# Filler matmuls on TensorE around the attention start, the spectral (DFT) stage and the start of the second MLP

A Trainium2 kernel in raw Bass, reviewed for correctness before it was run.

## The reference

~~~python
import numpy as np
import jax
import jax.numpy as jnp
def _softmax(x, axis=-1):
    return jax.nn.softmax(x, axis=axis)
def _gelu(x):
    return jax.nn.gelu(x, approximate=True)
def _silu(x):
    return jax.nn.silu(x)
def _sigmoid(x):
    return jax.nn.sigmoid(x)
def _layernorm(x, axis=-1, eps=1e-05):
    m = jnp.mean(x, axis=axis, keepdims=True)
    v = jnp.var(x, axis=axis, keepdims=True)
    return (x - m) / jnp.sqrt(v + eps)
def _scatter_add(tgt, idx, src, axis=0):
    return tgt.at[idx].add(src)
def _segment_sum(src, seg, n):
    return jax.ops.segment_sum(src, seg, n)
kernel_name = 'mk_conv_seq_d2_conv_nhwc768_r4_295d19'
def setup_inputs(seed: int=0):
    np.random.seed(seed)
    _w = jnp.asarray
    def _rec_inputs():
        import jax
        import jax.numpy as jnp
        _gk = jax.random.key(seed)
        x = -0.0008768 + 1.001 * jax.random.normal(jax.random.fold_in(_gk, 1), (1, 48, 48, 192), jnp.float32)
        return x
    x = _rec_inputs()
    def _L0_conv_setup():
        import jax, jax.numpy as jnp
        import numpy as np
        NUM_HEADS = 12
        LN_EPS = 1e-05
        def layernorm(x, g, b):
            mu = jnp.mean(x, axis=-1, keepdims=True)
            var = jnp.var(x, axis=-1, keepdims=True)
            return (x - mu) * jax.lax.rsqrt(var + LN_EPS) * g + b
        def _block(x, qkv_w, qkv_b, proj_w, proj_b, rel_pos_h, rel_pos_w, ln1_g, ln1_b, ln2_g, ln2_b, mlp_w1, mlp_b1, mlp_w2, mlp_b2):
            B, H, W, C = x.shape
            nh = NUM_HEADS
            hd = C // nh
            scale = hd ** (-0.5)
            shortcut = x
            xn = layernorm(x, ln1_g, ln1_b)
            qkv = xn.reshape(B, H * W, C) @ qkv_w + qkv_b
            qkv = qkv.reshape(B, H * W, 3, nh, hd).transpose(2, 0, 3, 1, 4)
            qkv = qkv.reshape(3, B * nh, H * W, hd)
            q, k, v = (qkv[0], qkv[1], qkv[2])
            attn = jnp.einsum('bqc,bkc->bqk', q * scale, k)
            coords = jnp.arange(H)[:, None] - jnp.arange(H)[None, :] + (H - 1)
            Rh = rel_pos_h[coords]
            Rw = rel_pos_w[coords]
            r_q = q.reshape(B * nh, H, W, hd)
            rel_h = jnp.einsum('bhwc,hkc->bhwk', r_q, Rh)
            rel_w = jnp.einsum('bhwc,wkc->bhwk', r_q, Rw)
            attn = (attn.reshape(B * nh, H, W, H, W) + rel_h[:, :, :, :, None] + rel_w[:, :, :, None, :]).reshape(B * nh, H * W, H * W)
            attn = jax.nn.softmax(attn, axis=-1)
            out = jnp.einsum('bqk,bkc->bqc', attn, v)
            out = out.reshape(B, nh, H, W, hd).transpose(0, 2, 3, 1, 4).reshape(B, H, W, C)
            out = out @ proj_w + proj_b
            x = shortcut + out
            xn2 = layernorm(x, ln2_g, ln2_b)
            h = jax.nn.gelu(xn2 @ mlp_w1 + mlp_b1, approximate=False)
            return x + (h @ mlp_w2 + mlp_b2)
        key = jax.random.key(seed)
        ks = jax.random.split(key, 16)
        B, H, W, C = (1, 48, 48, 192)
        hd = C // NUM_HEADS
        mlp_dim = 4 * C
        L = 2 * H - 1
        s = 0.02
        return {'x': jax.random.normal(ks[0], (B, H, W, C), jnp.float32), 'qkv_w': jax.random.normal(ks[1], (C, 3 * C), jnp.float32) * s, 'qkv_b': jnp.zeros((3 * C,), jnp.float32), 'proj_w': jax.random.normal(ks[2], (C, C), jnp.float32) * s, 'proj_b': jnp.zeros((C,), jnp.float32), 'rel_pos_h': jax.random.normal(ks[3], (L, hd), jnp.float32) * s, 'rel_pos_w': jax.random.normal(ks[4], (L, hd), jnp.float32) * s, 'ln1_g': jnp.ones((C,), jnp.float32), 'ln1_b': jnp.zeros((C,), jnp.float32), 'ln2_g': jnp.ones((C,), jnp.float32), 'ln2_b': jnp.zeros((C,), jnp.float32), 'mlp_w1': jax.random.normal(ks[5], (C, mlp_dim), jnp.float32) * s, 'mlp_b1': jnp.zeros((mlp_dim,), jnp.float32), 'mlp_w2': jax.random.normal(ks[6], (mlp_dim, C), jnp.float32) * s, 'mlp_b2': jnp.zeros((C,), jnp.float32)}
    _L0_conv_all = _L0_conv_setup()
    _L0_conv_in = {k: v for k, v in _L0_conv_all.items() if k in ('qkv_w', 'qkv_b', 'proj_w', 'proj_b', 'rel_pos_h', 'rel_pos_w', 'ln1_g', 'ln1_b', 'ln2_g', 'ln2_b', 'mlp_w1', 'mlp_b1', 'mlp_w2', 'mlp_b2')}
    del _L0_conv_all
    def _L1_conv_setup():
        import jax, jax.numpy as jnp
        import numpy as np
        DIM = 192
        NB = 8
        BS = DIM // NB
        HID = 4 * DIM
        LAM = 0.01
        SCALE = 0.02
        def layernorm(x, g, b, eps=1e-05):
            m = x.mean(axis=-1, keepdims=True)
            v = ((x - m) ** 2).mean(axis=-1, keepdims=True)
            return (x - m) / jnp.sqrt(v + eps) * g + b
        def softshrink(x, lam):
            return jnp.sign(x) * jnp.maximum(jnp.abs(x) - lam, 0.0)
        def cmul_add(ar, ai, w, b):
            wr, wi = (w[..., 0], w[..., 1])
            outr = jnp.einsum('bxyki,kio->bxyko', ar, wr) - jnp.einsum('bxyki,kio->bxyko', ai, wi) + b[..., 0]
            outi = jnp.einsum('bxyki,kio->bxyko', ai, wr) + jnp.einsum('bxyki,kio->bxyko', ar, wi) + b[..., 1]
            return (outr, outi)
        def afno2d(x, w1, b1, w2, b2):
            bias = x
            B, H, W, C = x.shape
            Wf = W // 2 + 1
            total_modes = H // 2 + 1
            kept = int(total_modes * 1.0)
            xf = jnp.fft.rfft2(x.astype(jnp.float32), axes=(1, 2), norm='ortho')
            xf = xf.reshape(B, H, Wf, NB, BS)
            xs = xf[:, total_modes - kept:total_modes + kept, :kept]
            xr, xi = (jnp.real(xs), jnp.imag(xs))
            o1r, o1i = cmul_add(xr, xi, w1, b1)
            o1r, o1i = (jax.nn.relu(o1r), jax.nn.relu(o1i))
            o2r, o2i = cmul_add(o1r, o1i, w2, b2)
            o2r, o2i = (softshrink(o2r, LAM), softshrink(o2i, LAM))
            full = jnp.zeros((B, H, Wf, NB, BS), dtype=xf.dtype)
            full = full.at[:, total_modes - kept:total_modes + kept, :kept].set(o2r + 1j * o2i)
            out = jnp.fft.irfft2(full.reshape(B, H, Wf, C), s=(H, W), axes=(1, 2), norm='ortho')
            return out.astype(x.dtype) + bias
        key = jax.random.key(seed)
        ks = jax.random.split(key, 12)
        B, H, W = (2, 90, 45)
        x = jax.random.normal(ks[0], (B, H, W, DIM), dtype=jnp.float32)
        w1 = SCALE * jax.random.normal(ks[1], (NB, BS, BS, 2), dtype=jnp.float32)
        b1 = SCALE * jax.random.normal(ks[2], (NB, BS, 2), dtype=jnp.float32)
        w2 = SCALE * jax.random.normal(ks[3], (NB, BS, BS, 2), dtype=jnp.float32)
        b2 = SCALE * jax.random.normal(ks[4], (NB, BS, 2), dtype=jnp.float32)
        g1 = jnp.ones((DIM,), jnp.float32)
        be1 = jnp.zeros((DIM,), jnp.float32)
        g2 = jnp.ones((DIM,), jnp.float32)
        be2 = jnp.zeros((DIM,), jnp.float32)
        lim1 = 1.0 / np.sqrt(DIM)
        lim2 = 1.0 / np.sqrt(HID)
        fc1_w = jax.random.uniform(ks[5], (DIM, HID), jnp.float32, -lim1, lim1)
        fc1_b = jax.random.uniform(ks[6], (HID,), jnp.float32, -lim1, lim1)
        fc2_w = jax.random.uniform(ks[7], (HID, DIM), jnp.float32, -lim2, lim2)
        fc2_b = jax.random.uniform(ks[8], (DIM,), jnp.float32, -lim2, lim2)
        return {'x': x, 'g1': g1, 'be1': be1, 'g2': g2, 'be2': be2, 'w1': w1, 'b1': b1, 'w2': w2, 'b2': b2, 'fc1_w': fc1_w, 'fc1_b': fc1_b, 'fc2_w': fc2_w, 'fc2_b': fc2_b}
    _L1_conv_all = _L1_conv_setup()
    _L1_conv_in = {k: v for k, v in _L1_conv_all.items() if k in ('g1', 'be1', 'g2', 'be2', 'w1', 'b1', 'w2', 'b2', 'fc1_w', 'fc1_b', 'fc2_w', 'fc2_b')}
    del _L1_conv_all
    return {'x': x, 'L0_conv_qkv_w': _L0_conv_in['qkv_w'], 'L0_conv_qkv_b': _L0_conv_in['qkv_b'], 'L0_conv_proj_w': _L0_conv_in['proj_w'], 'L0_conv_proj_b': _L0_conv_in['proj_b'], 'L0_conv_rel_pos_h': _L0_conv_in['rel_pos_h'], 'L0_conv_rel_pos_w': _L0_conv_in['rel_pos_w'], 'L0_conv_ln1_g': _L0_conv_in['ln1_g'], 'L0_conv_ln1_b': _L0_conv_in['ln1_b'], 'L0_conv_ln2_g': _L0_conv_in['ln2_g'], 'L0_conv_ln2_b': _L0_conv_in['ln2_b'], 'L0_conv_mlp_w1': _L0_conv_in['mlp_w1'], 'L0_conv_mlp_b1': _L0_conv_in['mlp_b1'], 'L0_conv_mlp_w2': _L0_conv_in['mlp_w2'], 'L0_conv_mlp_b2': _L0_conv_in['mlp_b2'], 'L1_conv_g1': _L1_conv_in['g1'], 'L1_conv_be1': _L1_conv_in['be1'], 'L1_conv_g2': _L1_conv_in['g2'], 'L1_conv_be2': _L1_conv_in['be2'], 'L1_conv_w1': _L1_conv_in['w1'], 'L1_conv_b1': _L1_conv_in['b1'], 'L1_conv_w2': _L1_conv_in['w2'], 'L1_conv_b2': _L1_conv_in['b2'], 'L1_conv_fc1_w': _L1_conv_in['fc1_w'], 'L1_conv_fc1_b': _L1_conv_in['fc1_b'], 'L1_conv_fc2_w': _L1_conv_in['fc2_w'], 'L1_conv_fc2_b': _L1_conv_in['fc2_b']}
def reference(x, L0_conv_qkv_w, L0_conv_qkv_b, L0_conv_proj_w, L0_conv_proj_b, L0_conv_rel_pos_h, L0_conv_rel_pos_w, L0_conv_ln1_g, L0_conv_ln1_b, L0_conv_ln2_g, L0_conv_ln2_b, L0_conv_mlp_w1, L0_conv_mlp_b1, L0_conv_mlp_w2, L0_conv_mlp_b2, L1_conv_g1, L1_conv_be1, L1_conv_g2, L1_conv_be2, L1_conv_w1, L1_conv_b1, L1_conv_w2, L1_conv_b2, L1_conv_fc1_w, L1_conv_fc1_b, L1_conv_fc2_w, L1_conv_fc2_b):
    import jax
    import jax.numpy as jnp
    def _L0_conv_ref(x, qkv_w, qkv_b, proj_w, proj_b, rel_pos_h, rel_pos_w, ln1_g, ln1_b, ln2_g, ln2_b, mlp_w1, mlp_b1, mlp_w2, mlp_b2):
        import jax, jax.numpy as jnp
        import numpy as np
        NUM_HEADS = 12
        LN_EPS = 1e-05
        def layernorm(x, g, b):
            mu = jnp.mean(x, axis=-1, keepdims=True)
            var = jnp.var(x, axis=-1, keepdims=True)
            return (x - mu) * jax.lax.rsqrt(var + LN_EPS) * g + b
        def _block(x, qkv_w, qkv_b, proj_w, proj_b, rel_pos_h, rel_pos_w, ln1_g, ln1_b, ln2_g, ln2_b, mlp_w1, mlp_b1, mlp_w2, mlp_b2):
            B, H, W, C = x.shape
            nh = NUM_HEADS
            hd = C // nh
            scale = hd ** (-0.5)
            shortcut = x
            xn = layernorm(x, ln1_g, ln1_b)
            qkv = xn.reshape(B, H * W, C) @ qkv_w + qkv_b
            qkv = qkv.reshape(B, H * W, 3, nh, hd).transpose(2, 0, 3, 1, 4)
            qkv = qkv.reshape(3, B * nh, H * W, hd)
            q, k, v = (qkv[0], qkv[1], qkv[2])
            attn = jnp.einsum('bqc,bkc->bqk', q * scale, k)
            coords = jnp.arange(H)[:, None] - jnp.arange(H)[None, :] + (H - 1)
            Rh = rel_pos_h[coords]
            Rw = rel_pos_w[coords]
            r_q = q.reshape(B * nh, H, W, hd)
            rel_h = jnp.einsum('bhwc,hkc->bhwk', r_q, Rh)
            rel_w = jnp.einsum('bhwc,wkc->bhwk', r_q, Rw)
            attn = (attn.reshape(B * nh, H, W, H, W) + rel_h[:, :, :, :, None] + rel_w[:, :, :, None, :]).reshape(B * nh, H * W, H * W)
            attn = jax.nn.softmax(attn, axis=-1)
            out = jnp.einsum('bqk,bkc->bqc', attn, v)
            out = out.reshape(B, nh, H, W, hd).transpose(0, 2, 3, 1, 4).reshape(B, H, W, C)
            out = out @ proj_w + proj_b
            x = shortcut + out
            xn2 = layernorm(x, ln2_g, ln2_b)
            h = jax.nn.gelu(xn2 @ mlp_w1 + mlp_b1, approximate=False)
            return x + (h @ mlp_w2 + mlp_b2)
        return _block(x, qkv_w, qkv_b, proj_w, proj_b, rel_pos_h, rel_pos_w, ln1_g, ln1_b, ln2_g, ln2_b, mlp_w1, mlp_b1, mlp_w2, mlp_b2)
    def _L1_conv_ref(x, g1, be1, g2, be2, w1, b1, w2, b2, fc1_w, fc1_b, fc2_w, fc2_b):
        import jax, jax.numpy as jnp
        import numpy as np
        DIM = 192
        NB = 8
        BS = DIM // NB
        HID = 4 * DIM
        LAM = 0.01
        SCALE = 0.02
        def layernorm(x, g, b, eps=1e-05):
            m = x.mean(axis=-1, keepdims=True)
            v = ((x - m) ** 2).mean(axis=-1, keepdims=True)
            return (x - m) / jnp.sqrt(v + eps) * g + b
        def softshrink(x, lam):
            return jnp.sign(x) * jnp.maximum(jnp.abs(x) - lam, 0.0)
        def cmul_add(ar, ai, w, b):
            wr, wi = (w[..., 0], w[..., 1])
            outr = jnp.einsum('bxyki,kio->bxyko', ar, wr) - jnp.einsum('bxyki,kio->bxyko', ai, wi) + b[..., 0]
            outi = jnp.einsum('bxyki,kio->bxyko', ai, wr) + jnp.einsum('bxyki,kio->bxyko', ar, wi) + b[..., 1]
            return (outr, outi)
        def afno2d(x, w1, b1, w2, b2):
            bias = x
            B, H, W, C = x.shape
            Wf = W // 2 + 1
            total_modes = H // 2 + 1
            kept = int(total_modes * 1.0)
            xf = jnp.fft.rfft2(x.astype(jnp.float32), axes=(1, 2), norm='ortho')
            xf = xf.reshape(B, H, Wf, NB, BS)
            xs = xf[:, total_modes - kept:total_modes + kept, :kept]
            xr, xi = (jnp.real(xs), jnp.imag(xs))
            o1r, o1i = cmul_add(xr, xi, w1, b1)
            o1r, o1i = (jax.nn.relu(o1r), jax.nn.relu(o1i))
            o2r, o2i = cmul_add(o1r, o1i, w2, b2)
            o2r, o2i = (softshrink(o2r, LAM), softshrink(o2i, LAM))
            full = jnp.zeros((B, H, Wf, NB, BS), dtype=xf.dtype)
            full = full.at[:, total_modes - kept:total_modes + kept, :kept].set(o2r + 1j * o2i)
            out = jnp.fft.irfft2(full.reshape(B, H, Wf, C), s=(H, W), axes=(1, 2), norm='ortho')
            return out.astype(x.dtype) + bias
        residual = x
        h = layernorm(x, g1, be1)
        h = afno2d(h, w1, b1, w2, b2)
        h = h + residual
        residual = h
        m = layernorm(h, g2, be2)
        m = jax.nn.gelu(m @ fc1_w + fc1_b, approximate=False) @ fc2_w + fc2_b
        return m + residual
    def _gn(v, G=32, eps=1e-05):
        B_, H_, W_, C_ = v.shape
        g = v.reshape(B_, H_, W_, G, C_ // G)
        m = jnp.mean(g, axis=(1, 2, 4), keepdims=True)
        s = jnp.var(g, axis=(1, 2, 4), keepdims=True)
        return ((g - m) / jnp.sqrt(s + eps)).reshape(v.shape)
    def _ln_c(v, eps=1e-06):
        m = jnp.mean(v, axis=-1, keepdims=True)
        s = jnp.var(v, axis=-1, keepdims=True)
        return (v - m) / jnp.sqrt(s + eps)
    def _ln_t(v, eps=1e-05):
        m = jnp.mean(v, axis=-1, keepdims=True)
        s = jnp.var(v, axis=-1, keepdims=True)
        return (v - m) / jnp.sqrt(s + eps)
    def _to_tokens(v):
        B_, H_, W_, C_ = v.shape
        return v.reshape(B_, H_ * W_, C_)
    def _from_tokens(t, like):
        return t.reshape(like.shape)
    x = _L0_conv_ref(x, L0_conv_qkv_w, L0_conv_qkv_b, L0_conv_proj_w, L0_conv_proj_b, L0_conv_rel_pos_h, L0_conv_rel_pos_w, L0_conv_ln1_g, L0_conv_ln1_b, L0_conv_ln2_g, L0_conv_ln2_b, L0_conv_mlp_w1, L0_conv_mlp_b1, L0_conv_mlp_w2, L0_conv_mlp_b2)
    x = _L1_conv_ref(x, L1_conv_g1, L1_conv_be1, L1_conv_g2, L1_conv_be2, L1_conv_w1, L1_conv_b1, L1_conv_w2, L1_conv_b2, L1_conv_fc1_w, L1_conv_fc1_b, L1_conv_fc2_w, L1_conv_fc2_b)
    return x
_drawn_inputs = setup_inputs
def setup_inputs(seed=0):
    import zlib
    import numpy as np
    out = dict(_drawn_inputs(seed))
    spreads = {'L0_conv_qkv_b': (0.0, 0.281),
     'L0_conv_proj_b': (0.0, 0.1),
     'L0_conv_ln1_g': (1.0, 0.6),
     'L0_conv_ln1_b': (0.0, 0.8),
     'L0_conv_ln2_g': (1.0, 0.6),
     'L0_conv_ln2_b': (0.0, 0.8),
     'L0_conv_mlp_b1': (0.0, 0.28),
     'L0_conv_mlp_b2': (0.0, 0.1),
     'L1_conv_g1': (1.0, 0.2),
     'L1_conv_be1': (0.0, 0.1),
     'L1_conv_g2': (1.0, 0.6),
     'L1_conv_be2': (0.0, 0.8)}
    factors = {'L0_conv_qkv_w': 7.229,
     'L0_conv_rel_pos_h': 8.0,
     'L0_conv_rel_pos_w': 8.0,
     'L1_conv_w1': 8.0,
     'L1_conv_b1': 8.0,
     'L1_conv_w2': 8.0,
     'L1_conv_b2': 6.074,
     'L1_conv_fc1_b': 7.341,
     'L1_conv_fc2_b': 5.241}
    for name, (base, spread) in spreads.items():
        noise = np.random.default_rng([zlib.crc32(name.encode()), seed]).standard_normal(out[name].shape)
        drawn = base * np.exp(spread * noise) if base else spread * noise
        out[name] = jnp.asarray(drawn.astype(out[name].dtype))
    for name, factor in factors.items():
        out[name] = (out[name] * factor).astype(out[name].dtype)
    return out
~~~

## The kernel before

This version passed the check below.

Parts that the change does not touch are left out, as marked.

~~~python
from contextlib import ExitStack
import concourse.bass as bass
from concourse import mybir
F32 = mybir.dt.float32
F16 = mybir.dt.float16
ALU = mybir.AluOpType
ACT = mybir.ActivationFunctionType
AX = mybir.AxisListType.X
ds = bass.ds
S = 48
N = S * S
C = 192
C2 = C // 2
NH = 12
HD = C // NH
SCALE = HD ** -0.5
T = 96
NT = N // T
CT = 4
NC = NT // CT
CW = CT * T
HID = 4 * C
HM = HID // 128
KT = N // 128
QW = 2 * CW
NQ = N // QW
STEPS = NQ * KT
GS = STEPS // NQ
MP = 5
MW = 464
GT = KT // NQ
GU = GT * MP
LEAD = 15
H3 = 3
OR = 6
OT = S // OR
KF = S // 2 + 1
NB = 8
BS = C // NB
R3 = S // 3
NV = 9
QR = 3 * HD + 4 * R3
LAM = 0.01
KG = 5
G = KF // KG
EPS = 1e-5
WS = 256.0
def chunks(eng, body):
# ... lines 49 to 52 left out
    body(NC - 1, False)
def wait_used(eng, sem, count):
    if not (isinstance(count, int) and count <= 0):
        eng.wait_ge(sem, count)
def norm_chunk(dve, nc, src, stats, mv, rstd, dst, sem, n, dst_free, beside_root=lambda: None):
    dve.nop(nofuse=True)
# ... lines 59 to 78 left out
def build(nc, d, out):
    ctx = ExitStack()
    with ctx:
        def sb(name, shape, dt=F32, where=ctx):
            return where.enter_context(nc.sbuf_tensor(name, shape, dt))
        def sem(name):
            return ctx.enter_context(nc.semaphore(name))
        def norm_sems(name):
            return {k: sem(f"{name}_{k}") for k in ("stats", "mean", "var", "rstd", "out")}
        kq_d = nc.dram_tensor("kq_d", (2, 2, C, N), F16).ap()
        qw_d = nc.dram_tensor("qw_d", (2, C, N), F16).ap()
        rel_d = nc.dram_tensor("rel_d", (2, NH, S, 2, N), F16).ap()
        m_d = nc.dram_tensor("m_d", (2, QW), F16).ap()
        u1_d = nc.dram_tensor("u1_d", (S, 2, KF, C), F32).ap()
        u2_d = nc.dram_tensor("u2_d", (S, 2, KF, C), F32).ap()
# ... lines 94 to 133 left out
        with ExitStack() as r:
            x1 = sb("x1", [T, NT, C], F32, r)
            xnt_all = sb("xnt_all", [C2, NC, 2, 2, CW], F16, r)
            r3 = sb("r3", [T, NT, C], F32, r)
        qc, kc = (sb(n, [128, 2, N], F16) for n in ("qc", "kc"))
        qv = sb("qv", [128, 2, NV, QW], F16)
        ka = sb("ka", [128, 2, N], F16)
# ... lines 141 to 158 left out
        h1 = sb("h1", [T, CT, C])
        hid = sb("hid", [128, HM, 2, CW], F16)
        u_sb = sb("u_sb", [4 * KF, CT, C])
        w_up.append(sb("w_up1", [C2, 2, 2, HID], F16))
# ... lines 163 to 169 left out
        ps = ctx.enter_context(nc.psum_tensor("ps", [128, 8, 512], F32))
# ... lines 171 to 266 left out
        NCONST = [0]
        FIRST = 16 * 5
# ... lines 269 to 296 left out
        ALL_CONSTS = 16 * (1 + 4 + 2 + 5 + 3 + 1 + 2 + 2 * NB)
        assert GU * 6 == 2 * GS * 5
        GROUP_K = LEAD % 5 + 5
        STORES = (16 * 4, 16 * 2)
# ... lines 301 to 323 left out
        U_HEAD = len(flat(1))
        U_ALL = len(before) + len(flat(0)) + (NH - 2) * U_HEAD + len(flat(NH - 1)) + 1
        PAIRS = STEPS // 2
# ... lines 327 to 330 left out
        FREE_BANK = 2
        M_STEP = 13
# ... lines 333 to 338 left out
        RING = 3
        assert U_HEAD % RING == 0 and MW * (MP - 1) < N <= MW * MP <= 512 * MP
        POOL_TILES = 4
        AT_SLOT, PROJECT_SLOT, NORM_SLOT = 64, 72, 92
# ... lines 343 to 351 left out
        def _(sp):
# ... lines 353 to 397 left out
            def load_c(n, p, step=None):
                parts = [(qc[0:HD, p, :], kq_d[1, 0:1, ds(n * HD, HD), :]),
                         (kc[0:HD, p, :], kq_d[0, 0:1, ds(n * HD, HD), :])]
                for ab in range(2):
                    parts.append((qc[HD + ab * S:HD + (ab + 1) * S, p, :], rel_d[ab, ds(n, 1), :, 0, :]))
# ... lines 403 to 413 left out
            def load_qv(n, q, b, step=None):
# ... lines 415 to 427 left out
                for i, (dst, src) in enumerate(parts):
                    if step is not None:
                        wait_used(sp, s_ps, step + i)
                    sp.dma_start(dst, src).then_inc(qv_in[b], 16)
            def m_through_dram(n, p, q, count):
                b = (p + q) % 2
                sp.wait_ge(unit_ok, count)
                sp.dma_start(m_d[b].rearrange("(k t) -> k t", t=128), mneg[:, :]).then_inc(m_out, 16)
                sp.wait_ge(m_out, 16 * (n * NQ + q + 1))
# ... lines 437 to 463 left out
            for s in range(4):
                if s == 3:
                    sp.wait_ge(q_out[0], 2 * STORES[0])
                    for p in range(2):
                        sp.dma_start(kc[HD:HD + 2 * S, p, :], d["c_onehot_c"]).then_inc(onehot_in[1], 16)
                    sp.wait_ge(q_out[1], STORES[1])
                    load_c(0, 0)
# ... lines 471 to 549 left out
        def _(pool):
# ... lines 551 to 603 left out
            def lo_of_hidden(c, sems, tiles=range(HM)):
                for m in tiles:
                    pool.wait_ge(sems["hi"], c * HM + m + 1)
                    nc.gpsimd.tensor_tensor(hid[:, m, 1, :], hid_f[:, m, :], hid[:, m, 0, :],
                                            ALU.subtract).then_inc(sems["lo"], 1)
            def residual(c):
# ... lines 610 to 647 left out
        def _(act):
# ... lines 649 to 703 left out
            def attn_chunk(c):
                wait_used(act, at_ps, c)
                nc.scalar.activation(at_c[:, :, :], attn[:, ds(c * CT, CT), :], ACT.Copy).then_inc(at_ok, 1)
            def attn_transposed(c, bank=4):
                act.wait_ge(at_ps, c + 1)
                wait_used(act, pr_ps, c)
                nc.scalar.activation(at_t[:, :, :], ps[0:C2, bank:bank + 2, 0:CW], ACT.Copy).then_inc(att_ok, 1)
            def norm_transposed(c, i, ps_sem, done, bank=4):
                act.wait_ge(ps_sem, c + 1)
                wait_used(act, x_lo, c + i * NC)
                for k in range(2):
                    nc.scalar.activation(xnt_f[:, k, :], ps[0:C2, bank + k, 0:CW], ACT.Identity,
                                         bias=shift[1 + i][:, k:k + 1], scale=gain[1 + i][:, k:k + 1])\
                      .then_inc(done, 1)
# ... lines 718 to 755 left out
            nc.scalar.activation(f_wn[:, :, :], f_w[:, 0, :, 1, :], ACT.Copy, scale=-1.0).then_inc(fw_neg, 1)
            period(NH - 2, 0)
            period(NH - 1, 1)
            out_group(NH - 1, 1, NQ - 1)
            def gelus(c, i, sems, between):
                wait_used(act, sems["lo"], c * HM)
                def hi(m):
                    act.wait_ge(sems["act"], c * HM + m + 1)
                    nc.scalar.activation(hid[:, m, 0, :], hid_f[:, m, :], ACT.Copy).then_inc(sems["hi"], 1)
                for m in range(HM):
                    if m == 2:
                        between()
                    act.wait_ge(sems["up_ps"], c * HM + m + 1)
                    nc.scalar.activation(hid_f[:, m, :], ps[:, m % 2, 0:CW], ACT.Gelu,
                                         bias=b_up[i][:, m:m + 1], scale=1 / WS).then_inc(sems["act"], 1)
                    if m == 1:
                        wait_used(act, sems["dn_ps"], c)
                    if m > 0:
                        hi(m - 1)
                hi(HM - 1)
            def spectrum(c):
                act.wait_ge(fw_ps, c + 1)
                wait_used(act, u_out, 16 * c)
                nc.scalar.activation(u_sb[:, :, :].rearrange("p (a b) c -> p a (b c)", a=2),
                                     ps[0:4 * KF, 6:8, 0:2 * C], ACT.Copy).then_inc(u_ok, 1)
            def block0(c, more):
                if more:
                    if is_at(c, 1):
                        act.wait_ge(unit_ok, U_ALL)
                    attn_chunk(c + 1)
                gelus(c, 0, up0, lambda: attn_transposed(c + 1) if more else None)
                if not is_at(c, 0):
                    spectrum(c - 1)
                if more:
                    norm_transposed(c + 1, 0, t2_ps, xn2_ok)
            chunks(act, block0)
            spectrum(NC - 1)
            def f_transformed(g):
                act.wait_ge(fh_ps, g + 1)
                wait_used(act, f1_ps, g)
                nc.scalar.activation(f_x[:, :, :, :, :].rearrange("p a k r h -> p a (k r h)"),
                                     ps[0:C2, 0:2, 0:KG * 2 * S], ACT.Copy).then_inc(fx_ok, 1)
            def f_inverse(g):
                act.wait_ge(fi_ps, g + 1)
                wait_used(act, fu_out, 32 * g)
                nc.scalar.activation(f_u[:, 0:4, :].rearrange("p (a b) c -> p a (b c)", a=2),
                                     ps[0:2 * S, 4:6, 0:2 * C], ACT.Copy)
                nc.scalar.activation(f_u[:, 4, :], ps[0:2 * S, 6, 0:C], ACT.Copy).then_inc(fu_ok, 1)
            f_transformed(0)
            for g in range(G):
                act.wait_ge(f1_ps, g + 1)
                wait_used(act, f2_ps, g)
                for k in range(2):
                    for r in range(2):
                        ins = nc.scalar.activation(
                            f_a[:, k, :, r, :],
                            ps[0:C2, 2 + k, r * KG * S:(r + 1) * KG * S].rearrange("p (k h) -> p k h", h=S),
                            ACT.Relu, bias=f_b1[:, r, k:k + 1])
                ins.then_inc(fa_ok, 1)
                if g > 0:
                    f_inverse(g - 1)
                if g + 1 < G:
                    f_transformed(g + 1)
            f_inverse(G - 1)
            def block1(c, more):
                gelus(c, 1, up1, lambda: None)
                if more:
                    norm_transposed(c + 1, 1, t4_ps, xn4_ok)
            norm_transposed(0, 1, t4_ps, xn4_ok)
            chunks(act, block1)
        @block.tensor
        def _(pe):
            def mm(o, l, r, start=True, stop=True):
                return nc.tensor.matmul(o, l, r, start=start, stop=stop)
            def mm_quarters(bank, w, l, r):
                for c in range(0, 128, 32):
                    ins = nc.tensor.matmul(ps[c:c + 32, bank, 0:w], l[:, c:c + 32], r, start=True, stop=True,
                                           tile_position=(0, c))
                return ins
            def transposes(src, bank):
                for k in range(2):
                    for t in range(CT):
                        ins = nc.tensor.transpose(ps[0:C2, bank + k, t * T:(t + 1) * T],
                                                  src[:, t, k * C2:(k + 1) * C2], ident[0:T, 0:T])
                return ins
            pe.wait_ge(first_in, FIRST)
            def transpose_chunk(c):
                pe.wait_ge(ln1["out"], c + 1)
                wait_used(pe, xnt_ok, 2 * c)
                transposes(xh2[c % 2], 0).then_inc(t1_ps, 1)
            transpose_chunk(0)
            pe.wait_ge(ones_row, 1)
            pe.wait_ge(wk_ok, 1)
            for c in range(NC):
                if c + 1 < NC:
                    transpose_chunk(c + 1)
                pe.wait_ge(xnt_ok, 2 * c + 2)
                for i in range(4):
                    wait_used(pe, kq_lo, 4 * (c - 1) + i + 1)
                    col = (C if i < 2 else 0) + (i % 2) * C2
                    xn = (xnk if i < 2 else xnt)[c % 2]
                    mm(ps[0:C2, 2 + i, 0:CW], w_qkv[0:C2, 0, col:col + C2], xn[0:C2, 0, :], stop=False)
                    mm(ps[0:C2, 2 + i, 0:CW], w_qkv[:, 1, col:col + C2], xn[:, 1, :],
                       start=False).then_inc(kq_ps, 1)
                wait_used(pe, v_ok, 3 * c)
                xk = xnk[c % 2]
                for j in range(3):
                    o = ps[:, 6 + j // 2, (j % 2) * C:(j % 2 + 1) * C]
                    mm(o, xk[0:C2, 0, j * 128:(j + 1) * 128], w_qkv[0:C2, 0, 2 * C:3 * C], stop=False)
                    ins = mm(o, xk[:, 1, j * 128:(j + 1) * 128], w_qkv[:, 1, 2 * C:3 * C], start=False)
                ins.then_inc(v_ps, 1)
            pe.wait_ge(stat_done, 4)
            pe.wait_ge(v_ok, 3 * NC)
            pe.wait_ge(kq_lo, 4 * NC)
            def op_tile(s, i):
                g, tile = s // 2, s * OT + i
                if tile >= 4:
                    pe.wait_ge(op_lo, tile - 3)
                for j in range(OR):
                    r, bank = OR * i + j, ps[0:2 * S, 2 * (i % 4) + j // 3, 0:9 * S]
                    if s % 2 == 0:
                        x = q96[0][:, g, :, r * S:(r + 1) * S]
                        o = bank.rearrange("p (n y) -> p n y", n=H3)[:, :, (j % 3) * S:(j % 3 + 1) * S]
                    else:
                        x = q96[1][:, g, :, :].rearrange("p i (b w h) -> p (i b) w h", b=NC, w=S)[:, :, r, :]
                        o = bank.rearrange("p (y x z) -> p y x z", y=3, z=8)[:, j % 3, :, :]
                    ins = mm(o, stat[s % 2][:, r, :], x)
                ins.then_inc(op_ps, 1)
            for s in range(4):
                for i in range(OT):
                    if s == 0:
                        pe.wait_ge(qh_in[(OR * (i + 1) - 1) // 16], 48)
                    elif s == 1 and i == 0:
                        pe.wait_ge(qw_in, 48 * NC // 2)
                    op_tile(s, i)
            pe.wait_ge(op_lo, 4 * OT)
            pe.wait_ge(onehot_in[1], 32)
            def ring_unit(n, p, unit, count, slot):
                kind, group, k = unit
                other = group // NQ % 2 if group > 0 else 0
                hp, q = (p + other) % 2, group % NQ
                if kind == "max" and q == 0 and k == 0:
                    pe.wait_ge(c_in[hp], 64 * ((n // 2) + 1 + (p if other else 0)))
                if not (isinstance(count, int) and count < RING):
                    ends = is_at(n, NH - 1) and kind == "out" and group > 0
                    pe.wait_ge(unit_ok, count - (0 if ends else RING - 1))
                if kind == "max":
                    qt, w = q * GT + k // MP, k % MP * MW
                    end = min(w + MW, N)
                    mm_quarters(slot, end - w, qc[0:HD + 2 * S, hp, qt * 128:(qt + 1) * 128],
                                kc[0:HD + 2 * S, hp, w:end]).then_inc(unit_ps, 1)
                elif kind == "mt":
                    pe.wait_ge(mx_red, n * NQ + group + 1)
                    nc.tensor.matmul(ps[0:GT, slot, 0:128], mx[:, q * GT:(q + 1) * GT], ident[:, :],
                                     start=True, stop=True, tile_position=(0, 0)).then_inc(unit_ps, 1)
                else:
                    pe.wait_ge(o_ok, n * NQ + group + 1)
                    for t in range(CT):
                        for c in range(0, T, 32):
                            ins = nc.tensor.matmul(ps[c:c + 32, slot, t * 2 * (HD + 1):(t + 1) * 2 * (HD + 1)],
                                                   o_sb[:, (NQ * p + group) % 2, t * T + c:t * T + c + 32],
                                                   sel[:, :, :].rearrange("p h c -> p (h c)"), start=True,
                                                   stop=True, tile_position=(0, c))
                    ins.then_inc(unit_ps, 1)
            def attn_transposed(c, bank=4):
                pe.wait_ge(at_ok, c + 1)
                wait_used(pe, xn2_ok, 2 * c)
                transposes(at_c, bank).then_inc(at_ps, 1)
            def project(c, bank=6):
                pe.wait_ge(att_ok, c + 1)
                for t in range(CT):
                    for k in range(2):
                        ins = mm(ps[0:T, bank + t // 2, (t % 2) * C:(t % 2 + 1) * C],
                                 at_t[:, k, t * T:(t + 1) * T], w_proj[:, k, :], start=(k == 0), stop=(k == 1))
                ins.then_inc(pr_ps, 1)
            def norm_transposed(c, norm, done, bank=4):
                pe.wait_ge(norm["out"], c + 1)
                transposes(xh2[0], bank).then_inc(done, 1)
            for u, unit in enumerate(before):
                ring_unit(0, 0, unit, u, u % RING)
            pe.wait_ge(v_one, 1)
            pe.wait_ge(onehot_in[0], 160)
            pe.wait_ge(sel_in, 16)
            def scores(n, p, s, j):
                k0, q = (s % GS) * 128, s // GS
                if j == 0 and (s >= 2 or not is_at(n, 0)):
                    pe.wait_ge(p_ok, n * STEPS + s - 1)
                v = (2 - s % GS // 6) * 3 + 2 - s % 3
                if s % GS == 0 and j == 0:
                    pe.wait_ge(qv_in[(p + q) % 2], 160 * (3 * (n // 2) + (3 * p + q) // 2 + 1))
                ins = mm_quarters(3 + 2 * (s % 2) + j, CW, ka[0:QR + 1, p, k0:k0 + 128],
                                  qv[0:QR + 1, (p + q) % 2, v, j * CW:(j + 1) * CW])
                if j == 1:
                    ins.then_inc(s_ps, 1)
            def values(n, p, s):
                q = s // GS
                pe.wait_ge(p_ok, n * STEPS + s + 2)
                if s % GS == 0 and not (is_at(n, 0) and q == 0):
                    pe.wait_ge(o_ok, n * NQ + q)
                for e in range(2):
                    for j in range(2):
                        r = 32 * (2 * e + j)
                        ins = nc.tensor.matmul(ps[r:r + 32, 7, 0:CW], v_ext[:, p, (s + e) % GS, :],
                                               prob[:, s4(p, s + e), j * CW:(j + 1) * CW],
                                               start=(s % GS == 0), stop=(s % GS == GS - 2),
                                               tile_position=(0, r))
                ins.then_inc(pv_ps, 1)
            def period(n, p):
                at, u = units_of(n), 0
                pe.wait_ge(k_in[p], 48 * ((n // 2) + 1))
                def slot_units(x):
                    nonlocal u
                    if is_at(n, NH - 1):
                        if x == AT_SLOT:
                            pe.wait_ge(unit_ok, units_before(n) + u)
                            attn_transposed(0, 0)
                        if x == PROJECT_SLOT:
                            project(0, 0)
                        if x == NORM_SLOT:
                            pe.wait_ge(x1_ok, 1)
                            norm_transposed(0, ln2, t2_ps, 0)
                    for unit in at[x]:
                        ring_unit(n, p, unit, units_before(n) + u, ring_slot(n, p, u))
                        u += 1
                for s in range(0, STEPS, 2):
                    scores(n, p, s, 0)
                    scores(n, p, s, 1)
                    slot_units(2 * s)
                    scores(n, p, s + 1, 0)
                    slot_units(2 * s + 1)
                    scores(n, p, s + 1, 1)
                    slot_units(2 * s + 2)
                    if s == 0 and not is_at(n, 0):
                        values(n - 1, 1 - p, STEPS - 2)
                    if s == 0:
                        pe.wait_ge(v_in, n + 1)
                    else:
                        values(n, p, s - 2)
                    slot_units(2 * s + 3)
            period(0, 0)
            period(1, 1)
            for i in range(1, NH // 2 - 1):
                period(2 * i, 0)
                period(2 * i + 1, 1)
            wait_consts(pe)
            period(NH - 2, 0)
            period(NH - 1, 1)
            values(NH - 1, 1, STEPS - 2)
            def up(c, i, sems, before_tile):
                x = chunk_of(xnt_all, c)
                def hi_products(m):
                    wait_used(pe, sems["act"], c * HM + m - 1 if m > 1 or not is_at(c, 0) else 0)
                    for k in range(2):
                        for part in range(2):
                            mm(ps[:, m % 2, 0:CW], w_up[i][:, k, part, m * 128:(m + 1) * 128], x[:, k, 0, :],
                               start=(k == 0 and part == 0), stop=False)
                def lo_products(m):
                    for k in range(2):
                        ins = mm(ps[:, m % 2, 0:CW], w_up[i][:, k, 0, m * 128:(m + 1) * 128], x[:, k, 1, :],
                                 start=False, stop=(k == 1))
                    ins.then_inc(sems["up_ps"], 1)
                pe.wait_ge(x_hi, i * NC + c + 1)
                hi_products(0)
                hi_products(1)
                pe.wait_ge(x_lo, i * NC + c + 1)
                lo_products(0)
                lo_products(1)
                for m in range(2, HM):
                    if m in before_tile:
                        before_tile[m]()
                    hi_products(m)
                    lo_products(m)
            def down(c, i, sems, half_way):
                def hi_products(t, tiles):
                    for m in tiles:
                        for part in range(2):
                            mm(down_tile(t), hid[:, m, 0, t * T:(t + 1) * T], w_dn[i][:, part, m, :],
                               start=(m == 0 and part == 0), stop=False)
                def lo_products(t):
                    for m in range(HM):
                        ins = mm(down_tile(t), hid[:, m, 1, t * T:(t + 1) * T], w_dn[i][:, 0, m, :],
                                 start=False, stop=(m == HM - 1))
                    return ins
                def down_tile(t):
                    return ps[0:T, 2 + t // 2, (t % 2) * C:(t % 2 + 1) * C]
                pe.wait_ge(sems["hi"], (c + 1) * HM - 1)
                wait_used(pe, sems["sum"], c)
                for t in (0, 2):
                    hi_products(t, range(HM - 1))
                pe.wait_ge(sems["hi"], (c + 1) * HM)
                for t in (0, 2):
                    hi_products(t, range(HM - 1, HM))
                pe.wait_ge(sems["lo"], (c + 1) * HM)
                for t in (0, 2):
                    lo_products(t)
                half_way()
                for t in (1, 3):
                    hi_products(t, range(HM))
                    ins = lo_products(t)
                ins.then_inc(sems["dn_ps"], 1)
            def dft(c):
                pe.wait_ge(h1_ok, c + 1)
                for j in range(2):
                    ins = mm(ps[0:4 * KF, 6 + j, 0:2 * C], dft_w[:, :],
                             h1[:, 2 * j:2 * j + 2, :].rearrange("p t c -> p (t c)"))
                ins.then_inc(fw_ps, 1)
            def block0(c, more):
                def project_next():
                    if is_at(c, 0):
                        ring_unit(NH - 1, 1, ("out", NQ - 1, 0), U_ALL - 1, FREE_BANK)
                    wait_used(pe, u_ok, c - 1)
                    project(c + 1)
                up(c, 0, up0, {2: lambda: attn_transposed(c + 1), 4: project_next} if more else {})
                if is_at(c, 0):
                    pe.wait_ge(unit_ok, U_ALL)
                else:
                    if more:
                        pe.wait_ge(x1_ok, c + 2)
                    else:
                        pe.wait_ge(u_ok, c - 1)
                    dft(c - 1)
                down(c, 0, up0, lambda: norm_transposed(c + 1, ln2, t2_ps) if more else None)
            pe.wait_ge(w_pair, 4)
            chunks(pe, block0)
            pe.wait_ge(u_ok, NC - 1)
            dft(NC - 1)
            def transform(g):
                pe.wait_ge(f_in_ok[g % 2], 32 * (g // 2 + 1))
                wait_used(pe, fx_ok, g)
                for k in range(2):
                    for f in range(KG):
                        ins = mm(ps[0:C2, k, f * 2 * S:(f + 1) * 2 * S], f_in[:, g % 2, f, k * C2:(k + 1) * C2],
                                 dft_h[:, 0, :])
                ins.then_inc(fh_ps, 1)
            def layer1(g):
                pe.wait_ge(fx_ok, g + 1)
                wait_used(pe, fa_ok, g)
                for k in range(2):
                    for r in range(2):
                        o = ps[0:C2, 2 + k, r * KG * S:(r + 1) * KG * S].rearrange("p (k h) -> p k h", h=S)
                        w_r, w_i = f_w[:, 0, k, 0, :], f_w[:, 0, k, 1, :]
                        mm(o, w_r, f_x[:, k, :, r, :], stop=False)
                        ins = mm(o, f_wn[:, k, :] if r == 0 else w_i, f_x[:, k, :, 1 - r, :], start=False)
                ins.then_inc(f1_ps, 1)
            def layer2(g):
                pe.wait_ge(fr_ok, g + 1)
                wait_used(pe, fu_ok, g)
                for f in range(KG):
                    for k in range(2):
                        o = ps[0:2 * S, 4 + f // 2, (f % 2) * C + k * C2:(f % 2) * C + (k + 1) * C2]
                        mm(o, f_a[:, k, f, :, :].rearrange("p r h -> p (r h)"), f_w[:, 1, k, 0, :], stop=False)
                        ins = mm(o, f_r[:, k, f, :, :].rearrange("p r h -> p (r h)"), f_w[:, 1, k, 1, :],
                                 start=False)
                ins.then_inc(f2_ps, 1)
            def inverse(g):
                pe.wait_ge(fo_ok, g + 1)
                for j in range(-(-KG // 2)):
                    w = min(2, KG - 2 * j)
                    ins = mm(ps[0:2 * S, 4 + j, 0:w * C], dft_h[:, 1, :],
                             f_o[:, 2 * j:2 * j + w, :].rearrange("p f c -> p (f c)"))
                ins.then_inc(fi_ps, 1)
            pe.wait_ge(fw_neg, 1)
            pe.wait_ge(up0["sum"], NC)
            pe.wait_ge(u_ok, NC)
            transform(0)
            for g in range(G):
                layer1(g)
                if g > 0:
                    inverse(g - 1)
                if g + 1 < G:
                    transform(g + 1)
                layer2(g)
            inverse(G - 1)
            def inverse_w(c):
                pe.wait_ge(u2_in, 16 * (c + 1))
                wait_used(pe, x3_ok, c)
                for j in range(2):
                    ins = mm(ps[0:T, 6 + j, 0:2 * C], idft_w[:, :],
                             u_sb[:, 2 * j:2 * j + 2, :].rearrange("p t c -> p (t c)"))
                ins.then_inc(iw_ps, 1)
            def block1(c, more):
                up(c, 1, up1, {2: lambda: inverse_w(c + 1)} if more else {})
                down(c, 1, up1, lambda: norm_transposed(c + 1, ln4, t4_ps) if more else None)
            pe.wait_ge(fu_ok, G)
            inverse_w(0)
            norm_transposed(0, ln4, t4_ps)
            chunks(pe, block1)
        @block.vector
        def _(dve):
            def norm1(c):
                dve.wait_ge(x_in[c % 2], 16 * (c // 2 + 1))
                norm_chunk(dve, nc, xin2[c % 2], stats, mv, rstd, xh2[c % 2], ln1, c,
                           lambda: wait_used(dve, t1_ps, c - 1))
            norm1(0)
            norm1(1)
            def table_parts(i):
                dve.wait_ge(rel_h16, i + 1)
                dve.wait_ge(halves, 1)
                nc.vector.scalar_tensor_tensor(out=rel_hi[i][:, :, :], in0=rel_hi[i][:, :, :],
                                               scalar=mask[:, 2:3], in1=rel[i][:, :, :],
                                               op0=ALU.mult, op1=ALU.add).then_inc(rel_pair, 1)
            for c in range(NC):
                if c + 2 < NC:
                    norm1(c + 2)
                if c < 2:
                    table_parts(c)
                for i in range(4):
                    dve.wait_ge(kq_hi, 4 * c + i + 1)
                    lo, hi, x = khl[:, c % 2, i, 1, :], khl[:, c % 2, i, 0, :], ps[0:C2, 2 + i, 0:CW]
                    nc.vector.tensor_tensor(lo, x, hi, ALU.subtract).then_inc(kq_lo, 1)
                dve.wait_ge(v_ps, c + 1)
                for j in range(3):
                    nc.vector.tensor_copy(v_all[:, :, ds(c * 3 + j, 1), :].rearrange("p n o c -> p n (o c)"),
                                          ps[:, 6 + j // 2, (j % 2) * C:(j % 2 + 1) * C]
                                          .rearrange("p (n c) -> p n c", c=HD)).then_inc(v_ok, 1)
            for p in range(2):
                dve.wait_ge(kq_out[p], 64 * NC // 2)
            dve.wait_ge(stat_done, 4)
            for s in range(4):
                if s >= 2:
                    dve.wait_ge(q_out[s % 2], STORES[s % 2])
                for i in range(OT):
                    dve.wait_ge(op_hi, s * OT + i + 1)
                    (out_hi, out_lo), x = operand_tiles(s, i)
                    nc.vector.tensor_tensor(out_lo, x, out_hi, ALU.subtract).then_inc(op_lo, 1)
            def lo_of_input(c, i):
                dve.wait_ge(x_hi, i * NC + c + 1)
                x = chunk_of(xnt_all, c)
                nc.vector.tensor_tensor(x[:, :, 1, :], xnt_f[:, :, :], x[:, :, 0, :], ALU.subtract).then_inc(x_lo, 1)
            def projected(c, bank=6):
                dve.wait_ge(pr_ps, c + 1)
                dve.wait_ge(xb_ok, c + 1)
                x1_c = x1[:, ds(c * CT, CT), :]
                nc.vector.tensor_tensor(x1_c.rearrange("p (a b) c -> p a (b c)", a=2), ps[0:T, bank:bank + 2, 0:2 * C],
                                        xb[:, :, :].rearrange("p (a b) c -> p a (b c)", a=2),
                                        ALU.add).then_inc(x1_ok, 1)
                dve.wait_ge(x1_ok, c + 1)
                norm_chunk(dve, nc, x1_c, stats, mv, rstd, xh2[0], ln2, c,
                           lambda: wait_used(dve, t2_ps, c))
            def ring_unit(n, p, unit, count, slot):
                kind, group, k = unit
                q = group % NQ
                dve.wait_ge(unit_ps, count + 1)
                if kind == "max":
                    if k == 0:
                        wait_used(dve, mx_red, 0 if is_at(n, 0) and group < NQ else n * NQ + group - 2)
                    nc.vector.tensor_reduce(mx_p[:, q * GT + k // MP, k % MP:k % MP + 1], ps[:, slot, 0:min(MW, N - k % MP * MW)], AX,
                                            ALU.max).then_inc(unit_ok, 1)
                    if k == GU - 1:
                        dve.wait_ge(unit_ok, count + 1)
                        nc.vector.tensor_reduce(mx[:, q * GT:(q + 1) * GT], mx_p[:, q * GT:(q + 1) * GT, :], AX,
                                                ALU.max).then_inc(mx_red, 1)
                elif kind == "mt":
                    if not (is_at(n, 0) and group == 0):
                        dve.wait_ge(m_out, 16 * (n * NQ + group))
                    nc.vector.tensor_scalar(mneg[:, :], ps[0:GT, slot, 0:128], -1.0, None,
                                            ALU.mult).then_inc(unit_ok, 1)
                else:
                    o = ps[0:T, slot, 0:2 * CT * (HD + 1)].rearrange("p (t h c) -> p h t c", h=2, c=HD + 1)
                    r = rden[:, :].rearrange("p (h t) -> p h t", h=2)
                    head = n - 1 if group < 0 else n
                    dve.wait_ge(unit_ok, count)
                    nc.vector.reciprocal(r, o[:, :, :, HD]).then_inc(den_ok, 1)
                    dve.wait_ge(den_ok, n * NQ + group + 1)
                    a = attn[:, 2 * CT * q:2 * CT * (q + 1), ds(head * HD, HD)]
                    nc.vector.tensor_tensor(a.rearrange("p (h t) c -> p h t c", h=2), o[:, :, :, 0:HD],
# ... lines 1222 to 1280 left out
            def lo_of_hidden(c, tiles):
                for m in tiles:
                    dve.wait_ge(up1["hi"], c * HM + m + 1)
                    nc.vector.tensor_tensor(hid[:, m, 1, :], hid_f[:, m, :], hid[:, m, 0, :],
                                            ALU.subtract).then_inc(up1["lo"], 1)
            def inverse(c, beside_root):
# ... lines 1287 to 1305 left out
_FLAT = ("L0_conv_qkv_w", "L0_conv_proj_w", "L0_conv_proj_b", "L0_conv_ln1_g", "L0_conv_ln1_b", "L0_conv_ln2_g",
# ... lines 1307 to 1353 left out
def kernel(**inputs):
# ... lines 1355 to 1371 left out
    d = {k: nc.dram_tensor(f"in_{k}", a.shape, mybir.dt.from_np(a.dtype), kind="ExternalInput").ap()
         for k, a in arrays.items()}
    out = nc.dram_tensor("out_0", (N, C), F32, kind="ExternalOutput").ap()
# ... lines 1375 to 1378 left out
~~~

## The change

TensorE sits idle where it waits for other engines: before the first attention period, around the forward and inverse DFT stages, and before the second MLP. A new helper, `stay_awake`, issues a tuned number of throwaway matmuls in those gaps, so that the array's clock gate does not fall back to half rate before the next real burst. Each filler reads resident fp16 data as both operands and writes a PSUM bank that is idle at that point. The next real matmul group in that bank starts with `start=True` and overwrites the result.

~~~diff
--- before.py
+++ after.py
@@ -831,8 +831,11 @@
                 for c in range(0, 128, 32):
                     ins = nc.tensor.matmul(ps[c:c + 32, bank, 0:w], l[:, c:c + 32], r, start=True, stop=True,
                                            tile_position=(0, c))
                 return ins
+            def stay_awake(count, bank, x):
+                for _ in range(count):
+                    mm(ps[:, bank, 0:CW], x[:, 0:128], x[:, 0:CW])
             def transposes(src, bank):
                 for k in range(2):
                     for t in range(CT):
                         ins = nc.tensor.transpose(ps[0:C2, bank + k, t * T:(t + 1) * T],
@@ -991,8 +994,9 @@
                         pe.wait_ge(v_in, n + 1)
                     else:
                         values(n, p, s - 2)
                     slot_units(2 * s + 3)
+            stay_awake(22, 7, kc[:, 0, :])
             period(0, 0)
             period(1, 1)
             for i in range(1, NH // 2 - 1):
                 period(2 * i, 0)
@@ -1077,9 +1081,11 @@
                 down(c, 0, up0, lambda: norm_transposed(c + 1, ln2, t2_ps) if more else None)
             pe.wait_ge(w_pair, 4)
             chunks(pe, block0)
             pe.wait_ge(u_ok, NC - 1)
+            stay_awake(34, 4, hid[:, 0, 0, :])
             dft(NC - 1)
+            stay_awake(44, 4, hid[:, 0, 0, :])
             def transform(g):
                 pe.wait_ge(f_in_ok[g % 2], 32 * (g // 2 + 1))
                 wait_used(pe, fx_ok, g)
                 for k in range(2):
@@ -1124,9 +1130,11 @@
                     inverse(g - 1)
                 if g + 1 < G:
                     transform(g + 1)
                 layer2(g)
+            stay_awake(14, 3, hid[:, 0, 0, :])
             inverse(G - 1)
+            stay_awake(42, 3, hid[:, 0, 0, :])
             def inverse_w(c):
                 pe.wait_ge(u2_in, 16 * (c + 1))
                 wait_used(pe, x3_ok, c)
                 for j in range(2):
@@ -1137,9 +1145,11 @@
                 up(c, 1, up1, {2: lambda: inverse_w(c + 1)} if more else {})
                 down(c, 1, up1, lambda: norm_transposed(c + 1, ln4, t4_ps) if more else None)
             pe.wait_ge(fu_ok, G)
             inverse_w(0)
+            stay_awake(30, 3, hid[:, 0, 0, :])
             norm_transposed(0, ln4, t4_ps)
+            stay_awake(8, 3, hid[:, 0, 0, :])
             chunks(pe, block1)
         @block.vector
         def _(dve):
             def norm1(c):
~~~

## The check

The check is the build for the chip, then a run in the instruction-level simulator with its race detector on. The run must end, and the outputs must be finite and agree with the reference within bounds. The ways it can end:

A. it passes
B. a data race: two accesses to the same memory (SBUF, PSUM or DRAM) that nothing orders, a PSUM bank conflict among them
C. a semaphore race: a wait that different increments can meet, or an increment or clear that is not ordered with a wait and can change what the wait sees
D. deadlock or hang: instructions wait on each other for ever, whether the build finds the cycle, the simulator stops, or the run times out
E. NaN or inf turns up in an output or on the way
F. wrong values: finite, but they differ from the reference by more than the check allows
G. a read of memory that was never written or still holds another tile's data, or an access out of bounds
H. the build refuses the kernel: no space, an operand or instruction that the hardware rules do not allow, or a check of the builder such as low-precision accumulation
I. the chip stops the program with an error

## The review, before the run

`stay_awake` issues `mm(ps[:, bank, 0:CW], x[:, 0:128], x[:, 0:CW])` with start and stop both true. It adds no semaphore increment or wait, so every existing count stays as it was. TensorE runs in program order, so later PE increments also cover the fillers.

**PSUM bank 7, 22 fillers before `period(0, 0)`.** The earlier users are the V tiles and `op_tile`.
- PE has already passed `pe.wait_ge(v_ok, 3 * NC)` and `pe.wait_ge(op_lo, 4 * OT)`.
- The `before` units use only banks 0 to 2.
- The next writer is `values`, whose first step has `start=True` in all four 32-row quadrants over 0:CW. Nothing of the filler survives. Safe.

**PSUM bank 4, 34 and 44 fillers around `dft(NC - 1)`.** The last real use is `norm_transposed(NC - 1, ln2, t2_ps)`, read by ScalarE into `xnt_f`.
- `up(NC - 1)` waits for `x_hi`, which follows that read.
- MLP work uses banks 0 to 3 and the DFT uses 6 and 7.
- `layer2(0)` reopens bank 4 later, on the same engine. Safe.

**PSUM bank 3, 14, 42, 30 and 8 fillers.** `layer1(G - 1)` wrote banks 2 and 3 and ScalarE read them into `f_a`.
- `layer2(G - 1)` consumes `f_a` after `pe.wait_ge(fr_ok, g + 1)`, so that read is over.
- The inverse uses banks 4 to 6, `inverse_w` uses 6 and 7, and the `ln4` transposes use 4 and 5.
- `down(0)` opens bank 3 afresh with `start=True`. Safe.

**Written-bits.** Each filler is a closed group, and no real group is open in its bank. Per the Trainium skill's "PSUM — Partial Sum Buffer", the next starting matmul clears the whole bank for its quadrants.

**`hid[:, 0, 0, :]` as source.** All 128 partitions and 384 columns are written by `hi(0)` in block0, and `down` waited for `sems["hi"]` and `sems["lo"]`.
- The next writer is ScalarE's `hi(0)` in block1. It comes after `act.wait_ge(sems["up_ps"], ...)`, which PE raises after every filler. Ordered.
- `hid` is allocated in `ctx`. Overlap with an `f_*` buffer cannot be excluded from the visible lines, but nothing suggests it.

**`kc[:, 0, :]` as source: order.** `ring_unit` waited for `c_in[0]`, and `pe.wait_ge(onehot_in[1], 32)` covers the one-hot rows. Reloads for head 2 come after PE work that follows the fillers. No race.

**`kc[:, 0, :]` as source: contents.** This place deserves the least trust. `kc` is declared `[128, 2, N]`, but only two writes fill it:
- `kc[0:HD, p, :]` covers partitions 0 to 15.
- `kc[HD:HD + 2 * S, p, :]` covers partitions 16 to 111.

Every earlier use stops there: `kc[0:HD + 2 * S, hp, w:end]`. The filler takes `x[:, ...]`, so the contraction runs over 128 rows, and rows 112 to 127 have no visible writer.

The shared tensors `x1`, `xnt_all` and `r3` have at most 96 partitions and are filled only later. The `op_tile` results are also 96 rows.

Those 16 rows therefore hold the simulator's NaN fill, in both the stationary and the moving operand. Every one of the 128 × 384 outputs in bank 7 sums NaN products and becomes NaN.

The final output would not be affected, because `values` overwrites bank 7. The result depends on whether the run tolerates a NaN produced on the way. Slicing to `kc[0:HD + 2 * S, 0, :]` would have closed the question.

**Shapes and build.** K=128, M=128, N=384, fp16 operands, fp32 output in one bank, all legal.

**Numerics.** No real value changes.

Chances: A 0.34, B 0.05, C 0.01, D 0.02, E 0.38, F 0.02, G 0.15, H 0.02, I 0.01.

Forecast: E

## The result

The version read memory that it had not written, or went out of bounds.

~~~text
RuntimeError: Attempt to read data for sbuf tensor kc (id: 61) accessed memory that's partially uninitialized
~~~

## The repair

A later version passed the same check. Against the failing version:

~~~diff
--- before.py
+++ after.py
@@ -989,19 +989,19 @@
                     scores(n, p, s + 1, 1)
                     slot_units(2 * s + 2)
                     if s == 0 and not is_at(n, 0):
                         values(n - 1, 1 - p, STEPS - 2)
                     if s == 0:
                         pe.wait_ge(v_in, n + 1)
                     else:
                         values(n, p, s - 2)
                     slot_units(2 * s + 3)
-            stay_awake(22, 7, kc[:, 0, :])
+            stay_awake(22, 7, kc[0:HD + 2 * S, 0, :])
             period(0, 0)
             period(1, 1)
             for i in range(1, NH // 2 - 1):
                 period(2 * i, 0)
                 period(2 * i + 1, 1)
             wait_consts(pe)
             period(NH - 2, 0)
             period(NH - 1, 1)
             values(NH - 1, 1, STEPS - 2)
~~~

## Why

**The fault.** The helper takes its operands as `mm(ps[:, bank, 0:CW], x[:, 0:128], x[:, 0:CW])`, so it contracts over every partition of the view it is given. The first call gives it all of them: `stay_awake(22, 7, kc[:, 0, :])`.

`kc` is declared with 128 partitions: `qc, kc = (sb(n, [128, 2, N], F16) for n in ("qc", "kc"))`. The two writes shown for plane 0 cover less:
- `kc[0:HD, p, :]` with HD = 192 // 12 = 16 covers partitions 0 to 15.
- `kc[HD:HD + 2 * S, p, :]` with S = 48 covers partitions 16 to 111.

Partitions 112 to 127 have no writer in the lines shown. The kernel before the change did not need one, because its matmul stops in time: `kc[0:HD + 2 * S, hp, w:end]` reads 112 rows.

**How the message comes about.**
1. PE passes `pe.wait_ge(onehot_in[1], 32)`.
2. The `before` units run and read only rows 0 to 111 of `kc`.
3. PE reaches the fillers, just ahead of `period(0, 0)`.
4. A filler reads 128 rows of `kc`, over columns 0:128 as the stationary operand and 0:384 as the moving one. CW is 4 · 96 = 384.
5. 112 of those rows are loaded and 16 are not. The tool reports memory that is "partially uninitialized" in "sbuf tensor kc".

The message names the tensor, not the instruction. No other read of `kc` shown goes past row 111, and the repair changes only this call, so the filler is the reader. The run stops at the read, before any product of those rows can count as a NaN.

**The repair.** One line changes: `stay_awake(22, 7, kc[0:HD + 2 * S, 0, :])`. The contraction is now 112 rows, the same range the real matmuls read. The output is still 128 × 384, because its partitions come from the 128 stationary columns and not from the contraction depth.

This cures the fault. It does not clear the unused rows to quiet the check; it stops reading them. The filler should take as long as before: the Trainium skill's "TensorE: Matmul & The Clock Gate" says weight-load time goes by columns and not by contraction rows, and that streaming goes by output columns. The timing was not run.

**What has nothing to do with it.** The six calls on `hid[:, 0, 0, :]` are unchanged in the version that passed. There `hi` in `gelus` writes all 128 partitions and 384 columns before PE uses them, so a whole-partition view is legal. The choice of banks 7, 4 and 3, the counts of fillers and the body of the helper also stayed as they were.

**What is not settled.** Zeroing rows 112 to 127 of `kc` would presumably have passed as well (not run). No run shows whether the fillers keep the array's clock up as they are meant to.

## On a chip

Probably only the checker objects. On a chip the 16 rows would hold leftover bytes, and the filler's result in bank 7 would be garbage or NaN, but `values` opens all four 32-row quadrants of that bank over 0:CW with `start=(s % GS == 0)`, and the Trainium skill's "PSUM — Partial Sum Buffer" says a first matmul overwrites rather than adds. This rests on that page and the code; it was not run on a chip.

## The review in hindsight

The review named the cause exactly: `kc` is written on rows 0 to 111, the filler reads 128, and "rows 112 to 127 have no visible writer". It even gave the slice that the repair uses. It then chose E over G.

The statement "Those 16 rows therefore hold the simulator's NaN fill" may well be right. The step that went wrong comes after it: "The result depends on whether the run tolerates a NaN produced on the way". That assumes the read goes through and only its product may be objected to. The order of events argues the other way: an operand is read before it is multiplied, so a check on unwritten bytes, the kind that case G describes, stops the run before a NaN product exists. What the review had found was a read of memory never written, which is what case G names, yet G got 0.15 and E 0.38.

The 0.34 for a pass seems to have leaned on the result being thrown away. Overwriting bank 7 protects the output; it does not make the operand read legal.

The rest held. The version that passed keeps every bank, every count and all the `hid` calls that the review cleared.

## What to carry to other kernels

When a change adds a reader to an existing buffer, even one whose result is discarded, compare the slice it reads with the slices that are written, and not with the declared shape. A tensor declared with 128 partitions may be loaded on fewer; the slices used by the older readers can hint at the real extent, as they did here. Here one unwritten part of a matmul operand stopped the run, although the output bank would have been overwritten later.
